# A change to a kernel

A Trainium2 kernel in Tile for eight cores. Each change is traced through the code before it is run; then its result is given, and at the end why.

## The inputs

From the reference program:

~~~python
kernel_name = 'mk_seq_postln_d1_jaxref_r8_e8b795'
~~~

The reference program's inputs, by name, type and shape, before any split over the cores:

~~~text
L0_attn_x: bfloat16 [4, 1024, 128]
L0_attn_Wqa: bfloat16 [128, 64]
L0_attn_Wqb: bfloat16 [64, 128]
L0_attn_Wkva: bfloat16 [128, 32]
L0_attn_Wkvb: bfloat16 [32, 64]
L0_attn_Wout: bfloat16 [128, 128]
L0_attn_bout: bfloat16 [128]
L0_ffn_Wqkv: bfloat16 [6, 128, 3072]
L0_ffn_q_scale: bfloat16 [6, 64]
L0_ffn_k_scale: bfloat16 [6, 64]
L0_ffn_Wo: bfloat16 [6, 1024, 128]
L0_ffn_ln_g: bfloat16 [6, 128]
L0_ffn_ln_b: bfloat16 [6, 128]
L0_ffn_W1: bfloat16 [6, 128, 682]
L0_ffn_b1: bfloat16 [6, 682]
L0_ffn_W2: bfloat16 [6, 341, 128]
L0_ffn_b2: bfloat16 [6, 128]
~~~

## The kernel

This version passes the check below.

~~~python
import numpy as np
import ml_dtypes
import concourse.bass as bass
from concourse import mybir
bf = mybir.dt.bfloat16
f32 = mybir.dt.float32
AF = mybir.ActivationFunctionType
ALU = mybir.AluOpType
AX = mybir.AxisListType
PSUM = bass.MemoryType.PSUM
NEG = -30000.0
DEPTH = 6
def input_shard_spec():
    return {
        "L0_attn_x": (("core_a", "core_b"), None, None),
        "L0_attn_Wqb": (None, "hbm"),
        "L0_attn_Wkvb": (None, "hbm"),
        "L0_attn_Wout": ("hbm", None),
    }
def _bf(a):
    return np.ascontiguousarray(np.asarray(a, np.float32).astype(ml_dtypes.bfloat16))
def _tables():
    t = {}
    t["ident"] = _bf(np.eye(128))
    t["identf"] = np.eye(128).astype(np.float32)
    cen = np.eye(128) - 1.0 / 128
    t["cen"] = _bf(cen)
    t["cenf"] = cen.astype(np.float32)
    t["mean"] = _bf(np.full((128, 128), 1.0 / 128))
    j = np.arange(32)
    inv = 1.0 / 10000.0 ** (2 * j / 64.0)
    base = (2 * j + 0.4 * 64) / (1.4 * 64)
    def rot(theta, sc=1.0):
        m = np.zeros((128, 128))
        for hp in range(2):
            a = 64 * hp + j
            b = a + 32
            m[a, a] = np.cos(theta) * sc
            m[b, a] = -np.sin(theta) * sc
            m[b, b] = np.cos(theta) * sc
            m[a, b] = np.sin(theta) * sc
        return m
    R = np.zeros((128, 64, 128))
    for p in range(64):
        R[:, p, :] = rot(inv * p)
    t["R"] = _bf(R)
    t["M"] = _bf(rot(-64.0 * inv, base**4))
    p = np.arange(64)
    b4 = np.tile(base, 4)[:, None]
    t["sqk"] = np.stack([b4 ** (p / 16.0), b4 ** (-p / 16.0)], 1).astype(np.float32)
    jj, ii = np.meshgrid(np.arange(32), np.arange(32), indexing="ij")
    own = np.where(jj <= ii, 0.0, NEG)
    prv = np.where(jj >= ii, 0.0, NEG)
    col = np.concatenate([prv, own, prv, own], 0)
    m = np.concatenate([col, col], 1)
    m0 = m.copy()
    m0[0:32, 32:64] = NEG
    t["mask2"] = _bf(np.stack([m0, m]))
    kk, qq = np.meshgrid(np.arange(128), np.arange(128), indexing="ij")
    t["causal"] = _bf(np.where(kk <= qq, 0.0, NEG))
    hs = np.zeros((128, 2))
    hs[:64, 0] = 1
    hs[64:, 1] = 1
    t["hsel"] = hs.astype(np.float32)
    oh = np.zeros((6, 6, 128))
    for i in range(6):
        oh[i, i] = 1
    t["onehot"] = _bf(oh.reshape(6, 768))
    invf = 1.0 / 10000.0 ** (np.arange(0, 8, 2) / 8.0)
    fr = np.outer(np.arange(1024), invf)
    c = np.zeros((80, 1024))
    s = np.zeros((80, 1024))
    for r in range(80):
        c[r] = np.cos(fr[:, (r % 8) // 2])
        s[r] = np.sin(fr[:, (r % 8) // 2])
    t["ropec"] = _bf(c)
    t["ropes"] = _bf(s)
    fl = np.zeros((2, 128, 1), np.float32)
    fl[1] = 1.0
    t["flag"] = fl
    return t
def kernel(tc, ins, outs):
    nc = tc.nc
    T = {k: nc.inline_tensor(v, name="tab_" + k) for k, v in _tables().items()}
    pid = nc.partition_id()
    half = pid % 2
    pair = (pid // 2) * 2
    X = ins["L0_attn_x"]
    out = outs[0]
    from contextlib import ExitStack
    with ExitStack() as st:
        cp = st.enter_context(tc.tile_pool(name="const", bufs=1))
        wp = st.enter_context(tc.tile_pool(name="work", bufs=2))
        sp = st.enter_context(tc.tile_pool(name="state", bufs=1))
        lp_ = st.enter_context(tc.tile_pool(name="layer", bufs=2))
        pbig = st.enter_context(tc.tile_pool(name="pbig", bufs=3, space=PSUM))
        psml = st.enter_context(tc.tile_pool(name="psml", bufs=2, space=PSUM))
        def big(shape=(128, 1024), dt=f32):
            return pbig.tile(list(shape), dt, tag="big", name="big")
        def small(shape, dt=f32):
            return psml.tile(list(shape), dt, tag="small", name="small")
        def ctile(name, shape, dt=bf, src=None, eng=None):
            t = cp.tile(list(shape), dt, name=name)
            if src is not None:
                (eng or nc.sync).dma_start(out=t[:], in_=src)
            return t
        xB = cp.tile([128, 8, 128], bf, name="xB")
        nc.sync.dma_start(out=xB[:], in_=X[0].rearrange("(c p) d -> p c d", p=128))
        ident = ctile("ident", (128, 128), src=T["ident"][:, :], eng=nc.scalar)
        WA = cp.tile([128, 96], bf, name="WA")
        nc.scalar.dma_start(out=WA[:, 0:64], in_=ins["L0_attn_Wqa"][:, :])
        nc.scalar.dma_start(out=WA[:, 64:96], in_=ins["L0_attn_Wkva"][:, :])
        WB = cp.tile([96, 64], bf, name="WB")
        nc.sync.dma_start(out=WB[0:64, :], in_=ins["L0_attn_Wqb"][:, :])
        nc.scalar.dma_start(out=WB[64:96, 0:32], in_=ins["L0_attn_Wkvb"][:, :])
        ropec = ctile("ropec", (80, 1024), src=T["ropec"][:, :])
        ropes = ctile("ropes", (80, 1024), src=T["ropes"][:, :], eng=nc.scalar)
        causal = ctile("causal", (128, 128), src=T["causal"][:, :])
        Wout = ctile("Wout", (64, 128), src=ins["L0_attn_Wout"][:, :], eng=nc.scalar)
        prow = cp.tile([31, 128], bf, name="prow")
        nc.sync.dma_start(out=prow[0:6, :], in_=ins["L0_ffn_ln_g"][:, :])
        nc.sync.dma_start(out=prow[6:12, :], in_=ins["L0_ffn_ln_b"][:, :])
        nc.sync.dma_start(out=prow[12:18, :], in_=ins["L0_ffn_b2"][:, :])
        for i, nm in ((18, "L0_ffn_q_scale"), (24, "L0_ffn_k_scale")):
            nc.scalar.dma_start(out=prow[i : i + 6, 0:64], in_=ins[nm][:, :])
            nc.scalar.dma_start(out=prow[i : i + 6, 64:128], in_=ins[nm][:, :])
        nc.sync.dma_start(out=prow[30:31, :], in_=ins["L0_attn_bout"][:].unsqueeze(0))
        qsb = cp.tile([128, 12, 64], bf, name="qsb")
        nc.scalar.dma_start(out=qsb[:, 0:6, :], in_=ins["L0_ffn_q_scale"][:, :].unsqueeze(0).to_broadcast([128, 6, 64]))
        nc.scalar.dma_start(out=qsb[:, 6:12, :], in_=ins["L0_ffn_k_scale"][:, :].unsqueeze(0).to_broadcast([128, 6, 64]))
        cenf = ctile("cenf", (128, 128), f32, src=T["cenf"][:, :])
        identf = ctile("identf", (128, 128), f32, src=T["identf"][:, :])
        cen = ctile("cen", (128, 128), src=T["cen"][:, :])
        meanm = ctile("meanm", (128, 128), src=T["mean"][:, :])
        hsel = ctile("hsel", (128, 2), f32, src=T["hsel"][:, :])
        onehot = ctile("onehot", (6, 768), src=T["onehot"][:, :])
        mask = ctile("mask", (128, 64), src=T["mask2"][1])
        mask0 = cp.tile([128, 64], bf, name="mask0")
        nc.sync.dma_start(out=mask0[:], in_=T["mask2"][bass.ds(half, 1)].rearrange("o p f -> (o p) f"))
        flag = cp.tile([128, 1], f32, name="flag")
        nc.sync.dma_start(out=flag[:], in_=T["flag"][bass.ds(half, 1)].rearrange("o p f -> (o p) f"))
        Wl, Wol, W1l, W1g, W2l = {}, {}, {}, {}, {}
        b1r = cp.tile([6, DEPTH, 128], bf, name="b1r")
        nc.gpsimd.memset(b1r[:], 0.0)
        R = ctile("R", (128, 64, 128))
        M = ctile("M", (128, 128))
        sqk = ctile("sqk", (128, 2, 64), f32)
        def load_layer(l):
            w = lp_.tile([128, 3072], bf, tag="Wqkv", name="Wqkv")
            wo = lp_.tile([128, 8, 128], bf, tag="Wo", name="Wo")
            w1 = lp_.tile([128, 6, 128], bf, tag="W1", name="W1")
            w2 = lp_.tile([128, 3, 128], bf, tag="W2", name="W2")
            Wl[l], Wol[l], W1l[l], W2l[l] = w, wo, w1, w2
            W1g[l] = lp_.tile([128, 6, 128], bf, tag="W1g", name="W1g")
            nc.gpsimd.memset(w1[:, 2, 64:128], 0.0)
            nc.gpsimd.memset(w1[:, 5, 64:128], 0.0)
            nc.gpsimd.memset(w2[64:128, 2, :], 0.0)
            nc.sync.dma_start(out=Wl[l][:], in_=ins["L0_ffn_Wqkv"][l])
            nc.sync.dma_start(out=Wol[l][:], in_=ins["L0_ffn_Wo"][l].rearrange("(t p) d -> p t d", p=128))
            W1 = ins["L0_ffn_W1"][l]
            for hf in range(2):
                o = 341 * hf
                nc.sync.dma_start(out=W1l[l][:, 3 * hf : 3 * hf + 2, :], in_=W1[:, o : o + 256].rearrange("p (i c) -> p i c", i=2))
                nc.sync.dma_start(out=W1l[l][:, 3 * hf + 2, 0:85], in_=W1[:, o + 256 : o + 341])
                b1 = ins["L0_ffn_b1"][l]
                nc.sync.dma_start(out=b1r[3 * hf : 3 * hf + 2, l, :], in_=b1[o : o + 256].rearrange("(i c) -> i c", i=2))
                nc.sync.dma_start(out=b1r[3 * hf + 2 : 3 * hf + 3, l, 0:85], in_=b1[o + 256 : o + 341].unsqueeze(0))
            W2 = ins["L0_ffn_W2"][l]
            nc.sync.dma_start(out=W2l[l][:, 0:2, :], in_=W2[0:256].rearrange("(i p) d -> p i d", p=128))
            nc.sync.dma_start(out=W2l[l][0:85, 2, :], in_=W2[256:341])
        load_layer(0)
        nc.scalar.dma_start(out=R[:], in_=T["R"][:, :, :])
        nc.scalar.dma_start(out=M[:], in_=T["M"][:, :])
        nc.scalar.dma_start(out=sqk[:], in_=T["sqk"][:, :, :])
        load_layer(1)
        recy = [sp.tile([128, 8, 2, 128], bf, name=f"recy{s}") for s in range(4)]
        rech = [sp.tile([128, 8, 48], bf, name=f"rech{l}") for l in range(DEPTH)]
        recp = [sp.tile([128, 8, 16], bf, name=f"recp{l}") for l in range(DEPTH)]
        recf = [sp.tile([128, 8, 128], bf, name=f"recf{s}") for s in range(4)]
        allrec = recy + rech + recp + recf
        cc = st.enter_context(
            tc.collective(replica_groups=[list(range(8))], shared_outs=[r[:] for r in allrec], sems=len(allrec))
        )
        semof = {id(r): cc.sems[i] for i, r in enumerate(allrec)}
        def bcast(rec, src):
            if len(rec.shape) == 4:
                cc.remote_dma_broadcast_einops(rec[:], src, remote_sem=semof[id(rec)], repeat="R p a f -> S p R a f")
            else:
                cc.remote_dma_broadcast_einops(rec[:], src, remote_sem=semof[id(rec)], repeat="R p f -> S p R f")
            cc.wait_inc(semof[id(rec)], 16, acquire=[rec[:]])
        ppsum = small((128, 31), bf)
        nc.tensor.transpose(ppsum[:], prow[:], ident[0:31, 0:31])
        pc = cp.tile([128, 31], f32, name="pc")
        nc.vector.tensor_copy(pc[:], ppsum[:])
        pcb = cp.tile([128, 31], bf, name="pcb")
        nc.vector.tensor_copy(pcb[:], ppsum[:])
        def clampsmall(t, n):
            m = wp.tile([128, 768], f32, tag="clm", name="clm", bufs=1)
            nc.vector.tensor_tensor(m[:, :n], t, t, ALU.mult)
            nc.vector.tensor_scalar(m[:, :n], m[:, :n], 1e-30, 1e-15, ALU.is_lt, ALU.mult)
            nc.vector.tensor_tensor(t, t, m[:, :n], ALU.add)
        clampsmall(pc[:, 18:30], 12)
        clampsmall(qsb[:].rearrange("p a b -> p (a b)"), 768)
        nw = cp.tile([128, 12], f32, name="nw")
        nc.vector.tensor_tensor(nw[:], pc[:, 18:30], pc[:, 18:30], ALU.mult)
        nc.vector.reciprocal(nw[:], nw[:])
        nsel = cp.tile([128, 12, 2], bf, name="nsel")
        for hp in range(2):
            nc.vector.tensor_scalar(nsel[:, :, hp], nw[:], hsel[:, hp : hp + 1], None, ALU.mult)
        mhalf = cp.tile([128, 128], f32, name="mhalf")
        nc.gpsimd.memset(mhalf[:], -0.5)
        ones = cp.tile([128, 1], bf, name="ones")
        nc.gpsimd.memset(ones[:], 1.0)
        biasT = cp.tile([6, DEPTH, 128], bf, name="biasT")
        def prep_layer(l):
            W = Wl[l]
            for i, o in ((l, 0), (6 + l, 1024)):
                v = W[:, o : o + 1024].rearrange("p (h d) -> p h d", d=64)
                nc.gpsimd.tensor_tensor(v, v, qsb[:, i, :].unsqueeze(1).to_broadcast([128, 16, 64]), ALU.mult)
            bp = small((128, 6))
            for i in range(6):
                nc.tensor.matmul(bp[:, i : i + 1], W1l[l][:, i, :], pcb[:, 6 + l : 7 + l], start=True, stop=True)
            bs = wp.tile([128, 6], bf, tag="bs", name="bs")
            nc.vector.tensor_copy(bs[:], bp[:])
            bt = small((6, 128), bf)
            nc.tensor.transpose(bt[:], bs[:], ident[:])
            nc.vector.tensor_tensor(biasT[:, l, :], bt[:], b1r[:, l, :], ALU.add)
            nc.gpsimd.tensor_scalar(
                W1g[l][:].rearrange("p a b -> p (a b)"), W1l[l][:].rearrange("p a b -> p (a b)"), pc[:, l : l + 1], None, ALU.mult
            )
        WQ = cp.tile([96, 80], bf, name="WQ")
        WR = cp.tile([96, 80], bf, name="WR")
        nc.vector.memset(WQ[:], 0.0)
        nc.vector.memset(WR[:], 0.0)
        nc.vector.tensor_copy(WQ[0:64, 0:64], WB[0:64, :])
        wk = WB[64:96, 0:32].rearrange("p (g d v) -> p g d v", g=2, v=2)
        nc.vector.tensor_copy(WQ[64:96, 64:80].rearrange("p (g d) -> p g d", g=2), wk[:, :, :, 0])
        WV = cp.tile([96, 16], bf, name="WV")
        nc.vector.tensor_copy(WV[64:96, :].rearrange("p (g d) -> p g d", g=2), wk[:, :, :, 1])
        wq2 = WQ[:].rearrange("p (i two) -> p i two", two=2)
        wr2 = WR[:].rearrange("p (i two) -> p i two", two=2)
        nc.vector.tensor_scalar(wr2[:, :, 0], wq2[:, :, 1], -1.0, None, ALU.mult)
        nc.vector.tensor_copy(wr2[:, :, 1], wq2[:, :, 0])
        xT = cp.tile([128, 8, 128], bf, name="xT")
        xp = big((128, 8, 128), bf)
        for c in range(8):
            nc.tensor.transpose(xp[:, c, :], xB[:, c, :], ident[:])
        nc.vector.tensor_copy(xT[:], xp[:])
        xTf = xT[:].rearrange("p a b -> p (a b)")
        ap_ = big((96, 1024))
        for i in range(2):
            nc.tensor.matmul(ap_[:, 512 * i : 512 * i + 512], WA[:], xTf[:, 512 * i : 512 * i + 512], start=True, stop=True)
        AT = cp.tile([96, 1024], bf, name="AT")
        nc.scalar.activation(AT[:], ap_[:], AF.Copy)
        qkp = big((80, 1024))
        qkr = big((80, 1024))
        for i in range(2):
            nc.tensor.matmul(qkp[:, 512 * i : 512 * i + 512], WQ[:], AT[:, 512 * i : 512 * i + 512], start=True, stop=True)
            nc.tensor.matmul(qkr[:, 512 * i : 512 * i + 512], WR[:], AT[:, 512 * i : 512 * i + 512], start=True, stop=True)
        t1 = cp.tile([80, 1024], bf, name="t1")
        t2 = cp.tile([80, 1024], bf, name="t2")
        qk = cp.tile([80, 1024], bf, name="qk")
        nc.vector.tensor_tensor(t1[:], qkp[:], ropec[:], ALU.mult)
        nc.vector.tensor_tensor(t2[:], qkr[:], ropes[:], ALU.mult)
        nc.vector.tensor_tensor(qk[:], t1[:], t2[:], ALU.add)
        KZ = cp.tile([64, 4, 1024], bf, name="KZ")
        nc.gpsimd.memset(KZ[:], 0.0)
        for g in range(2):
            for a in range(4):
                r = 32 * g + 8 * a
                (nc.sync if a % 2 else nc.scalar).dma_start(out=KZ[r : r + 8, a, :], in_=qk[64 + 8 * g : 72 + 8 * g, :])
        Vx = cp.tile([128, 8, 2, 9], bf, name="Vx")
        nc.vector.memset(Vx[:], 1.0)
        vps = small((128, 8, 16))
        for c in range(8):
            nc.tensor.matmul(vps[:, c, :], AT[64:96, 128 * c : 128 * c + 128], WV[64:96, :], start=True, stop=True)
        nc.vector.tensor_copy(Vx[:, :, :, 0:8], vps[:].rearrange("p c (g d) -> p c g d", g=2))
        linv1 = sp.tile([128, 8, 8], f32, name="linv1")
        ymsg = [sp.tile([128, 2, 128], bf, name=f"ymsg{s}") for s in range(4)]
        for s in (3, 2, 1, 0):
            for hf in range(2):
                c = s + 4 * hf
                O = small((128, 8, 9))
                for kc in range(c + 1):
                    S = big((128, 2, 4, 128))
                    diag = kc == c
                    if diag:
                        for g in range(2):
                            nc.tensor.matmul(
                                S[:, g], ident[:], causal[:].unsqueeze(1).to_broadcast([128, 4, 128]),
                                start=True, stop=False, skip_group_check=True,
                            )
                    for a in range(4):
                        for g in range(2):
                            nc.tensor.matmul(
                                S[:, g, a, :], KZ[32 * g : 32 * g + 32, a, 128 * kc : 128 * kc + 128],
                                qk[32 * g : 32 * g + 32, 128 * c : 128 * c + 128],
                                start=not diag, stop=True, skip_group_check=True,
                            )
                    PT = wp.tile([128, 8, 128], bf, tag="PT2", name="PT1", bufs=3)
                    nc.scalar.activation(
                        PT[:].rearrange("p a b -> p (a b)"), S[:].rearrange("p g a b -> p (g a b)"), AF.Exp, scale=8.0**-0.5
                    )
                    for h in range(8):
                        nc.tensor.matmul(
                            O[:, h, :], PT[:, h, :], Vx[:, kc, h // 4, :],
                            start=(kc == 0 and h == 0), stop=(kc == c), skip_group_check=True,
                        )
                nc.vector.reciprocal(linv1[:, c, :], O[:, :, 8])
                at = wp.tile([128, 64], bf, tag="at1", name="at1")
                nc.vector.tensor_tensor(
                    at[:].rearrange("p (h d) -> p h d", d=8), O[:, :, 0:8],
                    linv1[:, c, :].unsqueeze(2).to_broadcast([128, 8, 8]), ALU.mult,
                )
                atp = small((64, 128), bf)
                nc.tensor.transpose(atp[:], at[:], ident[:])
                ats = wp.tile([64, 128], bf, tag="ats1", name="ats1")
                nc.vector.tensor_copy(ats[:], atp[:])
                yp = small((128, 128))
                nc.tensor.matmul(yp[:], Wout[:], ats[:], start=True, stop=True)
                nc.vector.tensor_copy(ymsg[s][:, hf, :], yp[:])
            bcast(recy[s], ymsg[s][:])
            if s == 3:
                prep_layer(0)
        def layernorm(out_ap, xc):
            xcs = wp.tile([128, 128], f32, tag="xcs", name="xcs")
            nc.scalar.activation(xcs[:], xc[:], AF.Copy)
            sq = wp.tile([128, 128], bf, tag="fsq", name="fsq")
            nc.scalar.activation(sq[:], xc[:], AF.Square)
            vp = small((128, 1))
            nc.tensor.matmul(vp[:], sq[:], meanm[:, 0:1], start=True, stop=True)
            v = wp.tile([128, 1], f32, tag="rv", name="rv")
            nc.vector.tensor_scalar(v[:], vp[:], 1e-5, None, ALU.add)
            r = wp.tile([128, 1], f32, tag="rr", name="rr")
            nc.gpsimd.tensor_tensor(r[:], v[:], mhalf[:, 0:1], ALU.pow)
            rB = small((128, 128))
            nc.tensor.transpose(rB[:], r[:].to_broadcast([128, 128]), identf[:])
            nc.vector.tensor_tensor(out_ap, xcs[:], rB[:], ALU.mult)
        x1 = [sp.tile([128, 128], f32, name=f"x1_{s}") for s in range(4)]
        def first_ln(s):
            y = wp.tile([128, 128], f32, tag="y1", name="y1")
            a = recy[s][:, bass.ds(pair, 1), bass.ds(half, 1), :].rearrange("p a b f -> p (a b f)")
            b = recy[s][:, bass.ds(pair + 1, 1), bass.ds(half, 1), :].rearrange("p a b f -> p (a b f)")
            nc.vector.tensor_tensor(y[:], a, b, ALU.add)
            z = wp.tile([128, 128], f32, tag="z1", name="z1")
            xo = xT[:, bass.ds(half * 4 + s, 1), :].rearrange("p a f -> p (a f)")
            nc.vector.scalar_tensor_tensor(z[:], y[:], pc[:, 30:31], xo, ALU.add, ALU.add)
            zc = small((128, 128))
            nc.tensor.matmul(zc[:], cenf[:], z[:], start=True, stop=True)
            layernorm(x1[s][:], zc)
        def make_xs(x, xs):
            nc.gpsimd.tensor_copy(xs[0:64, 0:128], x[0:64, :])
            nc.gpsimd.tensor_copy(xs[64:128, 1:129], x[64:128, :])
        xs_cur = {}
        xs2 = {}
        xcur = list(x1)
        xms = {}
        I32 = mybir.dt.int32
        def nosync(ins, prev):
            tc.add_manual_dep(
                ins.ins, prev.ins.name,
                mybir.DependencyInfo(mybir.DependencyClass.NoSync, mybir.DependencyReason.DATA), reason="table order",
            )
        def layer_input(l, s):
            xs = wp.tile([128, 129], bf, tag=f"xsa{s}", name=f"xsa{s}", bufs=2)
            make_xs(xcur[s], xs)
            xs_cur[s] = xs
            if s == 3:
                nc.gpsimd.memset(xs[0:64, 128:129], 0.0)
                m = wp.tile([128, 48], bf, tag="hmsg", name="hmsg", bufs=2)
                nc.gpsimd.memset(m[:], 0.0)
                nc.gpsimd.tensor_copy(m[:, 0:33], xs[:, 96:129])
                bcast(rech[l], m[:])
        linv2 = sp.tile([128, DEPTH * 4, 16], bf, name="linv2")
        def rsqrt_norm(n2, n, c0):
            nv = wp.tile([n, 32], f32, tag=f"nv{n}", name="nv")
            x = nv[:, c0:32]
            nc.vector.tensor_scalar(x, n2[:, c0:32], 1e-24, None, ALU.max)
            it = wp.tile([n, 32], I32, tag=f"it{n}", name="it")
            nc.vector.tensor_scalar(it[:, c0:32], x.bitcast(I32), 1, -1, ALU.logical_shift_right, ALU.bitwise_xor)
            iy = wp.tile([n, 32], I32, tag=f"iy{n}", name="iy")
            nc.vector.tensor_scalar(iy[:, c0:32], it[:, c0:32], 1.0, float(0x5F3759E0), ALU.mult, ALU.add)
            y = iy[:, c0:32].bitcast(f32)
            h = wp.tile([n, 32], f32, tag=f"nh{n}", name="nh")
            t = wp.tile([n, 32], f32, tag=f"nt{n}", name="nt")
            hh, tt = h[:, c0:32], t[:, c0:32]
            nc.gpsimd.tensor_tensor(hh, y, y, ALU.mult)
            nc.gpsimd.tensor_tensor(hh, hh, x, ALU.mult)
            nc.gpsimd.tensor_scalar(tt, hh, 0.375, -1.25, ALU.mult, ALU.add)
            nc.gpsimd.tensor_tensor(tt, tt, hh, ALU.mult)
            rb = wp.tile([n, 32], bf, tag=f"rb{n}", name="rb")
            nc.vector.scalar_tensor_tensor(rb[:, c0:32], tt, 1.875, y, ALU.add, ALU.mult)
            return rb
        def norm_weights(n2, sq, i0, pi):
            for t in range(8):
                nc.tensor.matmul(n2[:, i0 + 2 * t : i0 + 2 * t + 2], sq[:, t, :], nsel[:, pi, :], start=True, stop=True)
        def bcast_norm(rb, i0, n):
            rp = small((128, 8, n), bf)
            for t in range(8):
                for hp in range(2):
                    i1 = i0 + 2 * t + hp
                    nc.tensor.transpose(
                        rp[64 * hp : 64 * hp + 64, t, :], rb[:, i1 : i1 + 1].to_broadcast([n, 64]), ident[0:n, 0:n],
                        tile_position=(0, 64 * hp),
                    )
            return rp
        P = {}
        def g_halo(l):
            W = Wl[l]
            hx = wp.tile([128, 48], bf, tag="hx", name="hx", bufs=1)
            hsrc = rech[l][:, bass.ds(pair, 1), :].rearrange("p a f -> p (a f)")
            nc.vector.tensor_scalar(hx[:], hsrc, flag[:, 0:1], None, ALU.mult)
            nc.gpsimd.tensor_copy(xs_cur[0][64:128, 0:1], hx[64:128, 32:33])
            ps = small((128, 8, 32))
            for t in range(8):
                nc.tensor.matmul(ps[:, t, :], W[:, 1024 + 128 * t : 1152 + 128 * t], hx[:, 0:32], start=True, stop=True)
            k1 = wp.tile([128, 8, 32], bf, tag="hk1", name="hk1", bufs=1)
            nc.scalar.activation(k1[:], ps[:], AF.Copy)
            sq = wp.tile([128, 8, 32], bf, tag="hsq", name="hsq", bufs=1)
            nc.gpsimd.tensor_tensor(sq[:], k1[:], k1[:], ALU.mult)
            yield
            n2 = small((32, 32))
            norm_weights(n2, sq, 16, 6 + l)
            rb = rsqrt_norm(n2, 32, 16)
            vh = big((32, 1024))
            for i in range(2):
                nc.tensor.matmul(
                    vh[:, 512 * i : 512 * i + 512], hx[:, 0:32], W[:, 2048 + 512 * i : 2560 + 512 * i], start=True, stop=True
                )
            nc.scalar.activation(P["VY", 0][0:32, :], vh[:], AF.Copy)
            yield
            rp = bcast_norm(rb, 16, 32)
            kn = wp.tile([128, 8, 32], bf, tag="hkn", name="hkn", bufs=1)
            nc.vector.tensor_tensor(kn[:], k1[:], rp[:], ALU.mult)
            ps = small((128, 32, 8))
            for i in range(32):
                nc.tensor.matmul(ps[:, i, :], R[:, 32 + i, :], kn[:, :, i], start=True, stop=True, skip_group_check=True)
            kh = wp.tile([128, 8, 32], bf, tag="kh", name="kh", bufs=1)
            nc.vector.tensor_tensor(
                kh[:], ps[:].rearrange("p i t -> p t i"), sqk[:, 1, 32:64].unsqueeze(1).to_broadcast([128, 8, 32]), ALU.mult
            )
            yield
            kp = small((128, 8, 32))
            nc.tensor.matmul(kp[:], M[:], kh[:], start=True, stop=True)
            kpv = wp.tile([128, 8, 32], bf, tag="kpvh", name="kpvh", bufs=1)
            nc.scalar.activation(kpv[:], kp[:], AF.Copy)
            P["kold", 0] = kpv[:]
        def g_proj(l, s):
            W = Wl[l]
            xs = xs_cur[s]
            if s > 0:
                nc.gpsimd.tensor_copy(xs[64:128, 0:1], xs_cur[s - 1][64:128, 128:129])
            xa = xs[:, 0:128]
            q1s, sqs = [], []
            for nm, o in (("q", 0), ("k", 1024)):
                ps = big((128, 8, 128))
                for t in range(8):
                    nc.tensor.matmul(ps[:, t, :], W[:, o + 128 * t : o + 128 * t + 128], xa, start=True, stop=True)
                q1 = wp.tile([128, 8, 128], bf, tag=f"{nm}1", name=f"{nm}1")
                nc.scalar.activation(q1[:], ps[:], AF.Copy)
                sq = wp.tile([128, 8, 128], bf, tag=f"{nm}sq", name=f"{nm}sq")
                (nc.vector if nm == "q" else nc.gpsimd).tensor_tensor(sq[:], q1[:], q1[:], ALU.mult)
                q1s.append(q1), sqs.append(sq)
            yield
            vp = big()
            for i in range(2):
                nc.tensor.matmul(vp[:, 512 * i : 512 * i + 512], xa, W[:, 2048 + 512 * i : 2560 + 512 * i], start=True, stop=True)
            V = wp.tile([128, 1024], bf, tag="V", name="V", bufs=3)
            nc.scalar.activation(V[:], vp[:], AF.Copy)
            VY = wp.tile([128, 1024], bf, tag="VY", name="VY", bufs=2)
            nc.sync.dma_start(out=VY[32:128, :], in_=V[0:96, :])
            P["V", s], P["VY", s] = V, VY
            n2 = small((128, 32))
            norm_weights(n2, sqs[0], 0, l)
            norm_weights(n2, sqs[1], 16, 6 + l)
            rb = rsqrt_norm(n2, 128, 0)
            yield
            qn = wp.tile([128, 2, 8, 128], bf, tag="qn", name="qn")
            for i in range(2):
                rp = bcast_norm(rb, 16 * i, 128)
                nc.vector.tensor_tensor(qn[:, i], q1s[i][:], rp[:], ALU.mult)
            yield
            src = qn[:].rearrange("p a t (b i) -> p (a t b) i", i=64)
            o = wp.tile([128, 2, 8, 128], bf, tag="qkr", name="qkr")
            dst = o[:].rearrange("p a t (b hh i) -> p a (t b) hh i", b=2, hh=2)
            for hh in (1, 0):
                ps = big((128, 32, 32))
                for i in range(32):
                    nc.tensor.matmul(
                        ps[:, i, :], R[:, 32 * hh + i, :], src[:, :, 32 * hh + i], start=True, stop=True, skip_group_check=True
                    )
                nc.vector.tensor_tensor(
                    dst[:, :, :, hh, :], ps[:].rearrange("p i (a tb) -> p a tb i", a=2),
                    sqk[:, :, 32 * hh : 32 * hh + 32].unsqueeze(2).to_broadcast([128, 2, 16, 32]), ALU.mult,
                )
            P["qk", s] = o
            yield
            kpp = small((128, 8, 2, 32))
            nc.tensor.matmul(
                kpp[:], M[:], o[:, 1].rearrange("p t (b two i) -> p t b two i", two=2, i=32)[:, :, :, 1, :], start=True, stop=True
            )
            kp = wp.tile([128, 8, 2, 32], bf, tag="kp", name="kp", bufs=3)
            nc.scalar.activation(kp[:], kpp[:], AF.Copy)
            P["kp", s] = kp
            if s < 3:
                P["kold", s + 1] = kp[:, :, 1, :]
                nc.sync.dma_start(out=P["VY", s + 1][0:32, :], in_=V[96:128, :])
        order = {"gelu": None, "exp": None}
        def g_attn(l, s):
            x = xcur[s]
            V, VY, qkr, kp, kpold = P["V", s], P["VY", s], P["qk", s], P["kp", s], P["kold", s]
            q, k = qkr[:, 0], qkr[:, 1]
            S = big((128, 2, 8, 2, 32))
            mk = mask0 if s == 0 else mask
            for hp in range(2):
                nc.tensor.matmul(
                    S[:, hp].rearrange("p t r i -> p t (r i)"), ident[:], mk[:].unsqueeze(1).to_broadcast([128, 8, 64]),
                    start=True, stop=False, skip_group_check=True,
                )
            for t in range(8):
                for hp in range(2):
                    pr = slice(64 * hp, 64 * hp + 64)
                    def kb(b):
                        return k[pr, t, 32 * b : 32 * b + 32]
                    lx = [kb(0), kb(1), kb(2), kb(3)]
                    qx = [1, 1, 3, 3]
                    ly = [kpold[pr, t, :], kb(0), kp[pr, t, 0, :], kb(2)]
                    qy = [0, 0, 2, 2]
                    for r, (ls, qs) in enumerate(((lx, qx), (ly, qy))):
                        for b in range(4):
                            nc.tensor.matmul(
                                S[32 * b : 32 * b + 32, hp, t, r, :], ls[b], q[pr, t, 32 * qs[b] : 32 * qs[b] + 32],
                                start=False, stop=True, skip_group_check=True, tile_position=(64 * hp, 32 * b),
                            )
            PT = wp.tile([128, 2, 8, 2, 32], bf, tag="PT2", name="PT2", bufs=3)
            e = nc.scalar.activation(
                PT[:].rearrange("p a b c d -> p (a b c d)"), S[:].rearrange("p a b c d -> p (a b c d)"), AF.Exp, scale=8.0
            )
            if s == 3 and order["gelu"] is not None:
                nosync(e, order["gelu"])
            order["exp"] = e
            yield
            O = big((128, 2, 8, 2, 32))
            lpA = small((128, 16))
            lpB = small((128, 16))
            for t in range(8):
                for hp in range(2):
                    for qb in range(4):
                        rt = qb // 2
                        rows = slice(64 * rt, 64 * rt + 64)
                        reg = 0 if qb % 2 else 1
                        vt = V if qb % 2 else VY
                        h = 2 * t + hp
                        nc.tensor.matmul(
                            O[64 * hp : 64 * hp + 64, rt, t, qb % 2, :], vt[rows, 64 * h : 64 * h + 64], PT[rows, hp, t, reg, :],
                            start=True, stop=True, skip_group_check=True, tile_position=(64 * rt, 64 * hp),
                        )
            for t in range(8):
                for hp in range(2):
                    for qb in range(4):
                        rt = qb // 2
                        rows = slice(64 * rt, 64 * rt + 64)
                        reg = 0 if qb % 2 else 1
                        h = 2 * t + hp
                        lp = lpB if rt else lpA
                        nc.tensor.matmul(
                            lp[32 * qb : 32 * qb + 32, h : h + 1], PT[rows, hp, t, reg, :], ones[rows, :],
                            start=True, stop=True, skip_group_check=True, tile_position=(64 * rt, 32 * qb),
                        )
            li = linv2[:, 4 * l + s, :]
            with nc.allow_low_precision(reason="softmax denominators feed a bf16 product"):
                nc.vector.reciprocal(li[0:64, :], lpA[0:64, :])
                nc.vector.reciprocal(li[64:128, :], lpB[64:128, :])
            osb = wp.tile([128, 8, 2, 64], bf, tag="osb", name="osb")
            nc.scalar.activation(
                osb[:].rearrange("p t r i -> p r t i"), O[:].rearrange("p r t b i -> p r t (b i)"), AF.Copy
            )
            yield
            lb = small((128, 8, 128), bf)
            for t in range(8):
                for hp in range(2):
                    nc.tensor.transpose(
                        lb[64 * hp : 64 * hp + 64, t, :], li[:, 2 * t + hp : 2 * t + hp + 1].to_broadcast([128, 64]), ident[:],
                        tile_position=(0, 64 * hp),
                    )
            aT = wp.tile([128, 8, 128], bf, tag="aT", name="aT")
            nc.vector.tensor_tensor(aT[:], osb[:].rearrange("p t r i -> p t (r i)"), lb[:], ALU.mult)
            yp = small((128, 128))
            for t in range(8):
                nc.tensor.matmul(yp[:], Wol[l][:, t, :], aT[:, t, :], start=(t == 0), stop=(t == 7))
            xm = wp.tile([128, 128], f32, tag=f"xm{s}", name="xm")
            nc.vector.tensor_tensor(xm[:], yp[:], x[:], ALU.add)
            xms[s] = xm
            xs = wp.tile([128, 129], bf, tag=f"xsf{s}", name=f"xsf{s}", bufs=2)
            xs2[s] = xs
            make_xs(xm, xs)
            if s == 3:
                m = wp.tile([128, 16], bf, tag="pmsg", name="pmsg")
                nc.gpsimd.memset(m[:], 0.0)
                nc.gpsimd.tensor_copy(m[64:128, 0:1], xs[64:128, 128:129])
                bcast(recp[l], m[:])
        def g_ffn(l, s):
            xm, xs = xms[s], xs2[s]
            if s == 0:
                hsrc = recp[l][64:128, bass.ds(pair, 1), 0:1].rearrange("p a f -> p (a f)")
                nc.vector.tensor_scalar(xs[64:128, 0:1], hsrc, flag[64:128, 0:1], None, ALU.mult)
            else:
                nc.gpsimd.tensor_copy(xs[64:128, 0:1], xs2[s - 1][64:128, 128:129])
            xc = small((128, 128))
            nc.tensor.matmul(xc[:], cen[:], xs[:, 0:128], start=True, stop=True)
            xn = wp.tile([128, 128], bf, tag="xn", name="xn", bufs=3)
            layernorm(xn[:], xc)
            yield
            hg = big((128, 8, 128))
            nc.tensor.matmul(hg[:, 0:4, :], biasT[:, l, :], onehot[:, 0:512], start=True, stop=False, skip_group_check=True)
            nc.tensor.matmul(hg[:, 4:6, :], biasT[:, l, :], onehot[:, 512:768], start=True, stop=False, skip_group_check=True)
            for i in range(6):
                nc.tensor.matmul(hg[:, i, :], W1g[l][:, i, :], xn[:], start=False, stop=True, skip_group_check=True)
            gl = wp.tile([128, 3, 128], bf, tag="gl", name="gl")
            g = nc.scalar.activation(gl[:], hg[:, 3:6, :], AF.Gelu)
            if s == 3:
                nosync(g, order["exp"])
            order["gelu"] = g
            hT = wp.tile([128, 3, 128], bf, tag="hT", name="hT")
            nc.vector.tensor_tensor(hT[:], hg[:, 0:3, :], gl[:], ALU.mult)
            yield
            fp = small((128, 128))
            for i in range(3):
                nc.tensor.matmul(fp[:], W2l[l][:, i, :], hT[:, i, :], start=(i == 0), stop=(i == 2))
            xo = wp.tile([128, 128], f32, tag=f"xo{s}", name="xo")
            nc.vector.scalar_tensor_tensor(xo[:], fp[:], pc[:, 12 + l : 13 + l], xm[:], ALU.add, ALU.add)
            xcur[s] = xo
            if l + 1 < DEPTH:
                layer_input(l + 1, s)
            else:
                yield
                final(s, xo)
        def final(s, x):
            z = wp.tile([128, 128], f32, tag="z1", name="z1")
            nc.vector.tensor_tensor(z[:], x[:], x1[s][:], ALU.add)
            zc = small((128, 128))
            nc.tensor.matmul(zc[:], z[:], cenf[:], start=True, stop=True)
            v = wp.tile([128, 1], f32, tag="fv", name="fv")
            sq = wp.tile([128, 128], bf, tag="fsq", name="fsq")
            nc.scalar.activation(sq[:], zc[:], AF.Square, accum_out=v[:])
            v2 = wp.tile([128, 1], f32, tag="fv2", name="fv2")
            nc.vector.tensor_scalar(v2[:], v[:], 1.0 / 128, 1e-5, ALU.mult, ALU.add)
            r = wp.tile([128, 1], f32, tag="fr", name="fr")
            nc.gpsimd.tensor_tensor(r[:], v2[:], mhalf[:, 0:1], ALU.pow)
            ob = wp.tile([128, 128], bf, tag="ob", name="ob")
            nc.vector.tensor_scalar(ob[:], zc[:], r[:, 0:1], None, ALU.mult)
            bcast(recf[s], ob[:])
            o4 = out.rearrange("b (hf c p) d -> c p (b hf) d", hf=2, p=128)
            nc.sync.dma_start(out=o4[s], in_=recf[s][:])
        for s in (3, 2, 1, 0):
            first_ln(s)
            layer_input(0, s)
        plan = []
        def put(t, f):
            plan.append((t, len(plan), f))
        def steps(mk, times):
            box = []
            def run():
                if not box:
                    box.append(mk())
                next(box[0], None)
            for t in times:
                put(t, run)
        for l in range(DEPTH):
            b = 23 * l
            if 0 < l < DEPTH - 1:
                put(b - 0.5, lambda l=l: load_layer(l + 1))
            if l + 1 < DEPTH:
                put(b + 16.5, lambda l=l: prep_layer(l + 1))
            steps(lambda l=l: g_halo(l), [b + 8.5, b + 10.5, b + 11.5, b + 12.5])
            for j in range(4):
                s = 3 - j
                steps(lambda l=l, s=s: g_proj(l, s), [b + 3 * j + i + (0.3 if j == 3 else 0) for i in range(5)])
                steps(lambda l=l, s=s: g_attn(l, s), [b + 3 * j + 8 + i for i in range(3)])
                steps(lambda l=l, s=s: g_ffn(l, s), [b + 3 * j + 14, b + 3 * j + 18, b + 3 * j + 19, b + 3 * j + 20])
        for _, _, f in sorted(plan, key=lambda z: (z[0], z[1])):
            f()
~~~

## The check

Each version is built for the chip and then run in the instruction-level simulator with its race detector on. The run must end, and the outputs must be finite and agree with the reference within bounds. A version can fail by a data race, a semaphore race, a deadlock, NaN or inf, wrong values, a read of memory that it has not written, or a refusal by the build. The simulator fills memory that was never written with NaN and refuses most reads of bytes that still belong to an earlier tile. Tile gives a tile its slot at its first write; tiles of one tag take their slots in the order in which the code first writes them, while other ready work may be reordered; a deadlock over slots is found when the kernel is built.

## Change 1, to the kernel above

~~~diff
--- before.py
+++ after.py
@@ -104,7 +104,7 @@
             if src is not None:
                 (eng or nc.sync).dma_start(out=t[:], in_=src)
             return t
-        xB = cp.tile([128, 8, 128], bf, name="xB")
+        xB = wp.tile([128, 8, 128], bf, tag="VY", name="xB", bufs=4)
         nc.sync.dma_start(out=xB[:], in_=X[0].rearrange("(c p) d -> p c d", p=128))
         ident = ctile("ident", (128, 128), src=T["ident"][:, :], eng=nc.scalar)
         WA = cp.tile([128, 96], bf, name="WA")
@@ -113,8 +113,10 @@
         WB = cp.tile([96, 64], bf, name="WB")
         nc.sync.dma_start(out=WB[0:64, :], in_=ins["L0_attn_Wqb"][:, :])
         nc.scalar.dma_start(out=WB[64:96, 0:32], in_=ins["L0_attn_Wkvb"][:, :])
-        ropec = ctile("ropec", (80, 1024), src=T["ropec"][:, :])
-        ropes = ctile("ropes", (80, 1024), src=T["ropes"][:, :], eng=nc.scalar)
+        ropec = wp.tile([80, 1024], bf, tag="V", name="ropec", bufs=4)
+        nc.sync.dma_start(out=ropec[:], in_=T["ropec"][:, :])
+        ropes = wp.tile([80, 1024], bf, tag="V", name="ropes", bufs=4)
+        nc.scalar.dma_start(out=ropes[:], in_=T["ropes"][:, :])
         causal = ctile("causal", (128, 128), src=T["causal"][:, :])
         Wout = ctile("Wout", (64, 128), src=ins["L0_attn_Wout"][:, :], eng=nc.scalar)
         prow = cp.tile([31, 128], bf, name="prow")
@@ -250,15 +252,15 @@
         ap_ = big((96, 1024))
         for i in range(2):
             nc.tensor.matmul(ap_[:, 512 * i : 512 * i + 512], WA[:], xTf[:, 512 * i : 512 * i + 512], start=True, stop=True)
-        AT = cp.tile([96, 1024], bf, name="AT")
+        AT = wp.tile([96, 1024], bf, tag="VY", name="AT", bufs=4)
         nc.scalar.activation(AT[:], ap_[:], AF.Copy)
         qkp = big((80, 1024))
         qkr = big((80, 1024))
         for i in range(2):
             nc.tensor.matmul(qkp[:, 512 * i : 512 * i + 512], WQ[:], AT[:, 512 * i : 512 * i + 512], start=True, stop=True)
             nc.tensor.matmul(qkr[:, 512 * i : 512 * i + 512], WR[:], AT[:, 512 * i : 512 * i + 512], start=True, stop=True)
-        t1 = cp.tile([80, 1024], bf, name="t1")
-        t2 = cp.tile([80, 1024], bf, name="t2")
+        t1 = wp.tile([80, 1024], bf, tag="V", name="t1", bufs=4)
+        t2 = wp.tile([80, 1024], bf, tag="VY", name="t2", bufs=4)
         qk = cp.tile([80, 1024], bf, name="qk")
         nc.vector.tensor_tensor(t1[:], qkp[:], ropec[:], ALU.mult)
         nc.vector.tensor_tensor(t2[:], qkr[:], ropes[:], ALU.mult)
@@ -277,7 +279,7 @@
         nc.vector.tensor_copy(Vx[:, :, :, 0:8], vps[:].rearrange("p c (g d) -> p c g d", g=2))
         linv1 = sp.tile([128, 8, 8], f32, name="linv1")
         ymsg = [sp.tile([128, 2, 128], bf, name=f"ymsg{s}") for s in range(4)]
-        for s in (3, 2, 1, 0):
+        for s in (3, 0, 1, 2):
             for hf in range(2):
                 c = s + 4 * hf
                 O = small((128, 8, 9))
@@ -384,10 +386,10 @@
             h = wp.tile([n, 32], f32, tag=f"nh{n}", name="nh")
             t = wp.tile([n, 32], f32, tag=f"nt{n}", name="nt")
             hh, tt = h[:, c0:32], t[:, c0:32]
-            nc.gpsimd.tensor_tensor(hh, y, y, ALU.mult)
-            nc.gpsimd.tensor_tensor(hh, hh, x, ALU.mult)
-            nc.gpsimd.tensor_scalar(tt, hh, 0.375, -1.25, ALU.mult, ALU.add)
-            nc.gpsimd.tensor_tensor(tt, tt, hh, ALU.mult)
+            nc.vector.tensor_tensor(hh, y, y, ALU.mult)
+            nc.vector.tensor_tensor(hh, hh, x, ALU.mult)
+            nc.vector.tensor_scalar(tt, hh, 0.375, -1.25, ALU.mult, ALU.add)
+            nc.vector.tensor_tensor(tt, tt, hh, ALU.mult)
             rb = wp.tile([n, 32], bf, tag=f"rb{n}", name="rb")
             nc.vector.scalar_tensor_tensor(rb[:, c0:32], tt, 1.875, y, ALU.add, ALU.mult)
             return rb
@@ -456,7 +458,7 @@
                 ps = big((128, 8, 128))
                 for t in range(8):
                     nc.tensor.matmul(ps[:, t, :], W[:, o + 128 * t : o + 128 * t + 128], xa, start=True, stop=True)
-                q1 = wp.tile([128, 8, 128], bf, tag=f"{nm}1", name=f"{nm}1")
+                q1 = wp.tile([128, 8, 128], bf, tag=f"{nm}1", name=f"{nm}1", bufs=3)
                 nc.scalar.activation(q1[:], ps[:], AF.Copy)
                 sq = wp.tile([128, 8, 128], bf, tag=f"{nm}sq", name=f"{nm}sq")
                 (nc.vector if nm == "q" else nc.gpsimd).tensor_tensor(sq[:], q1[:], q1[:], ALU.mult)
@@ -465,9 +467,9 @@
             vp = big()
             for i in range(2):
                 nc.tensor.matmul(vp[:, 512 * i : 512 * i + 512], xa, W[:, 2048 + 512 * i : 2560 + 512 * i], start=True, stop=True)
-            V = wp.tile([128, 1024], bf, tag="V", name="V", bufs=3)
+            V = wp.tile([128, 1024], bf, tag="V", name="V", bufs=4)
             nc.scalar.activation(V[:], vp[:], AF.Copy)
-            VY = wp.tile([128, 1024], bf, tag="VY", name="VY", bufs=2)
+            VY = wp.tile([128, 1024], bf, tag="VY", name="VY", bufs=4)
             nc.sync.dma_start(out=VY[32:128, :], in_=V[0:96, :])
             P["V", s], P["VY", s] = V, VY
             n2 = small((128, 32))
@@ -481,7 +483,7 @@
                 nc.vector.tensor_tensor(qn[:, i], q1s[i][:], rp[:], ALU.mult)
             yield
             src = qn[:].rearrange("p a t (b i) -> p (a t b) i", i=64)
-            o = wp.tile([128, 2, 8, 128], bf, tag="qkr", name="qkr")
+            o = wp.tile([128, 2, 8, 128], bf, tag="qkr", name="qkr", bufs=3)
             dst = o[:].rearrange("p a t (b hh i) -> p a (t b) hh i", b=2, hh=2)
             for hh in (1, 0):
                 ps = big((128, 32, 32))
@@ -499,7 +501,7 @@
             nc.tensor.matmul(
                 kpp[:], M[:], o[:, 1].rearrange("p t (b two i) -> p t b two i", two=2, i=32)[:, :, :, 1, :], start=True, stop=True
             )
-            kp = wp.tile([128, 8, 2, 32], bf, tag="kp", name="kp", bufs=3)
+            kp = wp.tile([128, 8, 2, 32], bf, tag="kp", name="kp", bufs=4)
             nc.scalar.activation(kp[:], kpp[:], AF.Copy)
             P["kp", s] = kp
             if s < 3:
@@ -536,7 +538,7 @@
             e = nc.scalar.activation(
                 PT[:].rearrange("p a b c d -> p (a b c d)"), S[:].rearrange("p a b c d -> p (a b c d)"), AF.Exp, scale=8.0
             )
-            if s == 3 and order["gelu"] is not None:
+            if s == 0 and order["gelu"] is not None:
                 nosync(e, order["gelu"])
             order["exp"] = e
             yield
@@ -601,7 +603,7 @@
                 bcast(recp[l], m[:])
         def g_ffn(l, s):
             xm, xs = xms[s], xs2[s]
-            if s == 0:
+            if s == 0 and l >= 0:
                 hsrc = recp[l][64:128, bass.ds(pair, 1), 0:1].rearrange("p a f -> p (a f)")
                 nc.vector.tensor_scalar(xs[64:128, 0:1], hsrc, flag[64:128, 0:1], None, ALU.mult)
             else:
@@ -618,7 +620,7 @@
                 nc.tensor.matmul(hg[:, i, :], W1g[l][:, i, :], xn[:], start=False, stop=True, skip_group_check=True)
             gl = wp.tile([128, 3, 128], bf, tag="gl", name="gl")
             g = nc.scalar.activation(gl[:], hg[:, 3:6, :], AF.Gelu)
-            if s == 3:
+            if s == 0:
                 nosync(g, order["exp"])
             order["gelu"] = g
             hT = wp.tile([128, 3, 128], bf, tag="hT", name="hT")
@@ -652,7 +654,7 @@
             bcast(recf[s], ob[:])
             o4 = out.rearrange("b (hf c p) d -> c p (b hf) d", hf=2, p=128)
             nc.sync.dma_start(out=o4[s], in_=recf[s][:])
-        for s in (3, 2, 1, 0):
+        for s in (3, 0, 1, 2):
             first_ln(s)
             layer_input(0, s)
         plan = []
@@ -667,16 +669,16 @@
             for t in times:
                 put(t, run)
         for l in range(DEPTH):
-            b = 23 * l
+            b = 12 * l
             if 0 < l < DEPTH - 1:
-                put(b - 0.5, lambda l=l: load_layer(l + 1))
+                put(b + 3.6, lambda l=l: load_layer(l + 1))
             if l + 1 < DEPTH:
-                put(b + 16.5, lambda l=l: prep_layer(l + 1))
-            steps(lambda l=l: g_halo(l), [b + 8.5, b + 10.5, b + 11.5, b + 12.5])
-            for j in range(4):
-                s = 3 - j
-                steps(lambda l=l, s=s: g_proj(l, s), [b + 3 * j + i + (0.3 if j == 3 else 0) for i in range(5)])
-                steps(lambda l=l, s=s: g_attn(l, s), [b + 3 * j + 8 + i for i in range(3)])
-                steps(lambda l=l, s=s: g_ffn(l, s), [b + 3 * j + 14, b + 3 * j + 18, b + 3 * j + 19, b + 3 * j + 20])
+                put(b + 8.6, lambda l=l: prep_layer(l + 1))
+            steps(lambda l=l: g_halo(l), [b - 0.5, b + 1.5, b + 2.5, b + 3.5])
+            for s in range(4):
+                e = 0.1 * s
+                steps(lambda l=l, s=s: g_proj(l, s), [b + s + i - e for i in range(5)])
+                steps(lambda l=l, s=s: g_attn(l, s), [b + s + 5 + i - e for i in range(3)])
+                steps(lambda l=l, s=s: g_ffn(l, s), [b + s + 8 - e, b + s + 9 - e, b + s + 10 - e, b + s + 11 - e])
         for _, _, f in sorted(plan, key=lambda z: (z[0], z[1])):
             f()
~~~

### Trace

1. Hunks in order.
 - `xB`, `AT` and `t2` move to work tag "VY" (4 slots); `ropec`, `ropes` and `t1` move to tag "V" (4 slots).
 - The first attention loop runs s = 3, 0, 1, 2.
 - Four `rsqrt_norm` operations move from gpsimd to vector.
 - `q1`/`k1` get 3 slots, `V` and `VY` 4, `qkr` 3, `kp` 4.
 - The `nosync` table-order edges sit at s == 0 instead of s == 3.
 - `g_ffn` tests `s == 0 and l >= 0`.
 - The `first_ln`/`layer_input` loop runs 3, 0, 1, 2.
 - The plan uses b = 12*l, ascending s, and new times for halo, proj, attn, ffn, load and prep.

2. Early tiles in tags V and VY. First writes in "VY" run xB, AT, t2, VY(0,0), and so on; in "V" they run ropec, ropes, t1, V(0,0). The last read of xB is the transposes, of AT the `vps` matmuls, and of t1/t2 the `qk` add. All of these precede the plan and wait on nothing later. The fifth VY tile, VY(0,1), takes xB's slot, which is free by then. No cycle here. Every moved tile has 2048 bytes per partition, equal to V's.

3. Space. Added: V +1 slot and VY +2 (6144 bytes), q1 and k1 +1 each (4096), qkr +1 (4096), kp +1 (1024), in all 15360. Removed from const: six tiles of 2048, 12288. Growth is 3 KiB. A rough total of const 52, state 36, layer 24 and work 75 KiB stays well below the 208 KiB that the Trainium skill's SBUF page gives as usable. Space is not the issue.

4. Vector arithmetic in `rsqrt_norm`. All operands are fp32 SBUF tiles starting at partition 0; `y` is an fp32 bitcast of `iy`. VectorE does multiply and add on such operands, and the tile dependencies order the chain. Legal.

5. Slot counts within one layer, with start spacing 0.9.
 - q1/k1 are written at b, b+0.9, b+1.8, b+2.7 and last read in the qn step at b+2 for s=0. The fourth write at b+2.7 finds slot 0 released.
 - qkr is written at b+3, 3.9, 4.8, 5.7; s=0 is read at b+4 and b+5, so 3 slots hold.
 - VY is written at b+1, 1.9, 2.8, 3.7 and read in attn step 2 at b+6 to b+8.7. The next layer's first write is at b+13, so 4 slots hold.
 - PT2 is written at b+5, 5.9, 6.8, 7.7; s=0 is read at b+6, so 3 slots hold.
 - qsq/ksq with 2 slots: written at b, 0.9, 1.8; s=0 read at b+1. These hold too.

6. Table-order edges. Exp(l,0) at b+5 depends on the last gelu, (l-1,3), at b-12+3+9-0.3 = b-0.3. Gelu(l,0) at b+9 depends on the last exp, (l,3), at b+7.7. Both edges point back in the trace, so they add no cycle.

7. Weights. `load_layer(l+1)` at b+3.6 reuses the slots of layer l-1. The last read of those is the third segment of `g_ffn(l-1,3)`, at b-12+13-0.3 = b+0.7. That is earlier, and for l=1 layer 2 reuses layer 0 in the same way. `prep_layer(l+1)` at b+8.6 follows the load. Closed.

8. The halo of the feed-forward: does `recp[l]` exist when it is read? The reader is `hsrc = recp[l][64:128, bass.ds(pair, 1), 0:1]` in the first segment of `g_ffn(l,0)`, at b+0+8 = b+8. The added `l >= 0` is true for every l, so the read always happens. The writer is `bcast(recp[l], m[:])`, under `if s == 3` in the third segment of `g_attn(l,s)`. That segment runs at b+3+5+2-0.3 = b+9.7.
 For l=0 the read is emitted at 8 and the broadcast with its `wait_inc(..., acquire=[rec[:]])` at 9.7. In the passing plan attn(3) third segment ran at b+10 and ffn(0) at b+23, so the wait came first.

9. Could anything else fill `recp[0]` earlier? It is a state tile with its own name and bufs=1. It has no memset, and its only other use is as a member of `shared_outs`, where the collective's handling of an unwritten tile is not printed. The only printed data writers are the broadcasts, one per core. A peer emits its own broadcast after its own read too. The dependency tracker sees the read ahead of the acquire, so it makes the later acquire follow the read, not the reverse. Nothing makes the read wait for a semaphore.

10. Can data land early by reordering or luck? A core's message comes from attn(0,3), whose `xs` is produced well after xm(0) on the same core. The ffn(0) read needs only `xs2[0]`, ready after attn(0,0) at 7. The cores run the same stream, so the read comes while recp[0] still holds its initial fill. The multiply by `flag` does not rescue half 0, because the multiply itself reads the unwritten bytes.

11. The layer halo shows the same inversion. `g_halo(l)` first segment at b-0.5 reads `rech[l]`. For l=0 `layer_input(0,3)` ran before the plan, first in the 3, 0, 1, 2 loop, so rech[0] is acquired. For l=1, b=12: the read is at 11.5. `layer_input(1,3)` is in the third segment of `g_ffn(0,3)`, at 0+3+10-0.3 = 12.7 (`g_ffn` has only two yields below the last layer). So rech[1] is read 1.2 plan units before its broadcast. For l=5, b=60: read at 59.5, broadcast at 60.7. The same happens for every l from 1 to 5.

12. Remaining plan checks. `P["VY", 0]` is set at b+1 and used by the halo at b+1.5. `P["kold", 0]` is set at b+3.5 and used at b+5. `P["VY", s+1]` is set at b+0.9s+1.9 and written into at b+0.9s+4. `xs_cur[0]` for layer l is set at b-2, before g_halo at b-0.5 and proj at b. The last layer's `final` is the fourth segment, and four times are given. These hold.

13. Other readings of the finding. The unguarded read also has no order against the peers' remote writes into the same bytes, which is a race as well. That write comes later than the read, so the unwritten read is met first. A builder refusal for a read before the first write is possible, but no printed line shows one.

14. Weighing. The slots, space and operand legality hold. The halo reads at b+8 (recp) and b-0.5 (rech, l ≥ 1) are emitted before the broadcasts that fill them, on every schedule. The earliest is recp[0] at plan time 8. The forecast is a failure by reading memory that was never written; a race with the remote write, or NaN, are the next most likely faces of the same fault.

Verdict before the run: it reads memory that it has not written, or goes out of bounds (chance of passing: 3 in 100).

### Result

The version read memory that it had not written, or went out of bounds.

~~~text
concourse.bass_interp.WorkerFailure: Worker process crashed during simulation: 1 (exit code 1), 2 (exit code 1), 3 (exit code 1), 4 (exit code 1), 5 (exit code 1), 6 (exit code 1), 7 (exit code 1), 8 (exit code 1)
Worker 1 raised RuntimeError: Attempt to read data for sbuf tensor recp0_225 (id: 49) accessed memory that's uninitialized
(The other workers' errors are in this exception's `raised`, and on stderr.)
~~~

## Why change 1 failed

Another version passed the same check. Against the failing version (the hunks that bear on the fault; 7 others are left out):

~~~diff
--- before.py
+++ after.py
@@ -669,16 +670,15 @@
             for t in times:
                 put(t, run)
         for l in range(DEPTH):
-            b = 12 * l
+            b = 14 * l
             if 0 < l < DEPTH - 1:
                 put(b + 3.6, lambda l=l: load_layer(l + 1))
             if l + 1 < DEPTH:
-                put(b + 8.6, lambda l=l: prep_layer(l + 1))
-            steps(lambda l=l: g_halo(l), [b - 0.5, b + 1.5, b + 2.5, b + 3.5])
+                put(b + 9.6, lambda l=l: prep_layer(l + 1))
+            steps(lambda l=l: g_halo(l), [b - 0.4, b + 1.3, b + 2.3, b + 3.3])
             for s in range(4):
-                e = 0.1 * s
-                steps(lambda l=l, s=s: g_proj(l, s), [b + s + i - e for i in range(5)])
-                steps(lambda l=l, s=s: g_attn(l, s), [b + s + 5 + i - e for i in range(3)])
-                steps(lambda l=l, s=s: g_ffn(l, s), [b + s + 8 - e, b + s + 9 - e, b + s + 10 - e, b + s + 11 - e])
+                steps(lambda l=l, s=s: g_proj(l, s), [b + 0.5 * s + i for i in range(5)])
+                steps(lambda l=l, s=s: g_attn(l, s), [b + 0.5 * s + 5.2 + i for i in range(3)])
+                steps(lambda l=l, s=s: g_ffn(l, s), [b + 8.75 + 0.5 * ((s - 1) % 4) + i for i in range(4)])
         for _, _, f in sorted(plan, key=lambda z: (z[0], z[1])):
             f()
~~~

The message names `recp0`, the halo buffer of the feed-forward in layer 0. `g_ffn(l, 0)` reads it through `hsrc = recp[l][64:128, bass.ds(pair, 1), 0:1]`. Its only printed writer is `bcast(recp[l], m[:])`, in the third segment of `g_attn(l, 3)`. In the failing plan the read stands at b + 0 + 8 = b+8, while the broadcast stands at b + 3 + 5 + 2 - 0.3 = b+9.7. For l=0 the read is therefore traced first, on bytes nothing has filled.

The deciding rule is a settled fact: `cc.wait_inc` with `acquire=` holds later reads and writes of the buffer. A read traced before it does not wait for that count. `l >= 0` is always true and guards nothing.

The repair's new plan puts the third segment of `g_attn(l, 3)` at b + 1.5 + 5.2 + 2 = b+8.7. The term `8.75 + 0.5 * ((s - 1) % 4)` moves s=0 to last, at b+10.25. The read now follows the acquire: a cure, not a silenced check. The original plan was safe too, with b+10 before b+23.

A chip would be harmed: the code has the halo read old SBUF bytes before the peers' data. No chip run is shown.

The trace in hindsight. Step 8 decided it, with 8 against 9.7. Step 3 is false: "work 75 KiB". The widest tags alone (q1, k1, qsq, ksq, V, VY, qn, qkr, kp, PT2, osb, aT) come to 74 KiB, and clm, xm and xo add 11, so at least 85. "const 52" is about the figure before the six tiles left; about 40 remains. The simulator started, so the build found space.

Step 9's account of the dependency tracker was a guess, but its conclusion, that nothing makes the read wait, follows from the rule on `cc.wait_inc` above. The message closes step 13's doubt: the read is refused in simulation, not at build. Step 13's claim that the read has no order against the peers' remote writes is unsupported: no printed line or message shows how the collective orders a peer's write after this core's earlier read. Step 11's `rech` inversion (11.5 against 12.7) was real; the passing version lacks it: broadcast at 11.75, read at 13.6.

To carry over. When a plan of timed segments is reordered or compressed, compare for each received buffer the time of its broadcast and `wait_inc` with the time of its first read; a read traced before the acquire is not held by it.
